# A change to a kernel

A Trainium2 kernel in raw Bass. Each change is traced through the code before it is run; then its result is given, and at the end why.

## The inputs

The reference program's inputs, by name, type and shape:

~~~text
L0_attn_x: float32 [4, 512, 256]
L0_attn_Wx: float32 [512, 256]
L0_attn_Wz: float32 [512, 256]
L0_attn_WB: float32 [8192, 256]
L0_attn_WC: float32 [8192, 256]
L0_attn_Wdt: float32 [64, 256]
L0_attn_Wlam: float32 [64, 256]
L0_attn_Wth: float32 [4096, 256]
L0_attn_A_log: float32 [64]
L0_attn_Bn_w: float32 [128]
L0_attn_Cn_w: float32 [128]
L0_attn_B_bias: float32 [64, 128]
L0_attn_C_bias: float32 [64, 128]
L0_attn_Wout: float32 [256, 512]
L0_ffn_Wr: float32 [64, 256]
L0_ffn_Wg: float32 [64, 256, 96]
L0_ffn_Wu: float32 [64, 256, 96]
L0_ffn_Wd: float32 [64, 96, 256]
~~~

## The kernel

This version passes the check below. Parts that the changes do not touch are left out, as marked.

~~~python
from contextlib import ExitStack, nullcontext
import numpy as np
import concourse.bass as bass
from concourse import mybir
F32 = mybir.dt.float32
F32R = mybir.dt.float32r
I32, U32 = mybir.dt.int32, mybir.dt.uint32
ALU = mybir.AluOpType
ACT = mybir.ActivationFunctionType
AX_X = mybir.AxisListType.X
P = 128
BATCH, SEQ, D = 4, 512, 256
SG = 2
KD = D // P
NE, NI, TOPK = 64, 96, 8
TT = SEQ // P
RT = SG * TT
NH2 = BATCH // SG
NBK = 2 * NE
NXG, NWD, NYS = 3, 4, 3
NI2 = 2 * NI
SLOTS = NBK * P
NH, HP, NS = 64, 8, 128
NP = NH // 2
CL = 64
NC = SEQ // CL
# ... lines 27 to 31 left out
BCW, THW = 4 * KD * P, KD * P
# ... lines 33 to 36 left out
class Signal:
    def __init__(self, every, ctx, nc, name, ahead=0, unit=1):
        self.sem, self.first, self.unit = ctx.enter_context(nc.semaphore(name)), 1 + ahead, unit
        every.append(self)
    def at(self, n):
        return n * self.unit + self.first
def split_matmul(e, dst, pairs, start, stop):
    n, c, ins = len(pairs) * 3, 0, None
# ... lines 45 to 50 left out
def build(nc, x_in, w_gu, w_down, w_router, w_att, w_x, w_z, w_dtl, w_dth, a_log, w_out, bias_in, norm_w_in,
          rank_in, ident_in, cst_in, out):
    with ExitStack() as ctx:
        signals = []
        def ev(name, ahead=0):
            return Signal(signals, ctx, nc, name, ahead)
        def arr(name):
            return Signal(signals, ctx, nc, name, unit=16)
        def soft(name):
            return Signal(signals, ctx, nc, name, ahead=-1, unit=16)
        def sb_in(c):
            return lambda name, shape, dt=F32: c.enter_context(nc.sbuf_tensor(name, shape, dt))
        bank = [ctx.enter_context(nc.psum_tensor(f"bank{i}", [P, SEQ], F32)) for i in range(8)]
        sb = sb_in(ctx)
        xs = sb("xs", [P, BATCH, KD, SEQ])
        xn = sb("xn", [P, KD, SEQ + 2])
        xh, xl = sb("xh", [P, KD, SEQ], F32R), sb("xl", [P, KD, SEQ], F32R)
        xc, sq = sb("xc", [P, KD, SEQ]), sb("sq", [P, KD, SEQ])
# ... lines 69 to 71 left out
        ident = sb("ident", [P, P])
# ... lines 73 to 80 stand in the diff
        constant = lambda n: cst[:, CST[n][0]:CST[n][0] + CST[n][1]]
# ... lines 82 to 87 stand in the diff
            std1, rstd1 = sb("std1", [P, TT]), sb("rstd1", [P, TT])
            lmax, wsum, wrec = sb("lmax", [P, RT]), sb("wsum", [P, RT]), sb("wrec", [P, RT])
# ... lines 90 to 101 stand in the diff
            wd = [sb(f"wd{i}", [NI, D]) for i in range(NWD)]
# ... lines 103 to 106 left out
            acc = [sb(f"acc{i}", [P, D]) for i in range(2)]
# ... lines 108 to 113 left out
        xd, yd = ([nc.dram_tensor(f"{n}{i}", [SLOTS, D], F32, kind="Internal").ap() for i in range(NH2)] for n in ("xd", "yd"))
        watt_dram = nc.dram_tensor("watt_dram", [NP, P, 2, ATW], F32R, kind="Internal").ap().bitcast(F32)
        attn_ctx = ctx
        sb = sb_in(attn_ctx)
# ... lines 118 to 122 left out
        sqt = sb("sqt", [P, 2, SEQ])
# ... lines 124 to 130 stand in the diff
        st = sb("st", [P, 32 * NC])
        ysb = sb("ysb", [P, TT, DIN])
        decay_t = sb("decay_t", [P, NC, NP, 2])
        dt_bc, al_bc = ([sb(f"{n}{i}", [P, SEQ]) for i in range(2)] for n in ("dt_bc", "al_bc"))
# ... lines 135 to 141 stand in the diff
        wdtl_sb = xbc[2][:, 0, 0:KD * 2 * NH].rearrange("p (k n) -> p k n", k=KD)
        wdth_sb = xbc[2][:, 1, 0:KD * NH].rearrange("p (k n) -> p k n", k=KD)
        neg_a = sb("neg_a", [NH, 1])
        bias = sb("bias", [P, NP, 4])
        norm_w = sb("norm_w", [P, 4])
        stdr = decay_t[0:8, :, :, :].rearrange("p k q a -> p (k q a)")
# ... lines 148 to 153 stand in the diff
        afr = ths
        dth = rot[0][0:NH, 0, :]
        alpha = rot[0][0:NH, 1, :]
# ... lines 157 to 167 left out
        row_dram = nc.dram_tensor("row_dram", [NP, 2, ROWW], F32, kind="Internal").ap()
# ... lines 169 to 175 stand in the diff
        e_mean, e_xc, e_sq, e_var, e_std, e_rstd, e_xn, e_xh, e_xl = (
            ev(n) for n in "e_mean e_xc e_sq e_var e_std e_rstd e_xn e_xh e_xl".split())
        e_lg, e_sub, e_ex, e_chain, e_mask, e_rank, e_tc, e_row = (
            ev(n) for n in "e_lg e_sub e_ex e_chain e_mask e_rank e_tc e_row".split())
        e_idx, e_owner, e_w8, e_xtT, e_xt = (ev(n) for n in "e_idx e_owner e_w8 e_xtT e_xt".split())
        e_xgT, e_xe, e_gu, e_sl, e_hh, e_hTm, e_hT, e_dn, e_ys = (
            ev(n) for n in "e_xgT e_xe e_gu e_sl e_hh e_hTm e_hT e_dn e_ys".split())
        e_cm, e_aT = ev("e_cm"), ev("e_aT")
        e_xo = ev("e_xo")
        def end_phase(e, n):
            e.drain().then_inc(e_phase.sem, 1)
            e.wait_ge(e_phase.sem, e_phase.at(5 * (n + 1)))
            e.nop(nofuse=True)
        def stream(s):
            if isinstance(s, int):
                return lambda k: xs[:, s, k, :]
            return lambda k: xs[:, bass.ds(s, 1), k, :].rearrange("p a t -> p (a t)")
# ... lines 193 to 195 left out
        def layernorm_pe(e, r, streams):
            runs = [(r + i, x) + LN_TILES[i] for i, x in enumerate(streams)]
            for r, x, xc, sq, xn, h, l, std, rstd, mb, vb in runs:
                for k in range(KD):
                    ins = e.matmul(mb[:, :], mean_w[:, :], x(k), start=k == 0, stop=k == KD - 1)
                ins.then_inc(e_mean.sem, 1)
            for r, x, xc, sq, xn, h, l, std, rstd, mb, vb in runs:
                e.wait_ge(e_sq.sem, e_sq.at(r + 1))
                for t in range(TT):
                    for k in range(KD):
                        ins = e.matmul(vb[:, t:t + 1], sq[:, k, t * P:(t + 1) * P], mean_w[:, 0:1], start=k == 0, stop=k == KD - 1)
                ins.then_inc(e_var.sem, 1)
            for r, x, xc, sq, xn, h, l, std, rstd, mb, vb in runs:
                e.wait_ge(e_rstd.sem, e_rstd.at(r + 1))
                for t in range(TT):
                    ins = e.matmul(mb[:, t * P:(t + 1) * P], rstd[:, t:t + 1].to_broadcast([P, P]), ident[:, :], start=True, stop=True)
                ins.then_inc(e_rb.sem, 1)
        def layernorm_dve(e, r, streams, b=None):
            runs = [(r + i, x) + LN_TILES[i] for i, x in enumerate(streams)]
            for r, x, xc, sq, xn, h, l, std, rstd, mb, vb in runs:
                e.wait_ge(e_mean.sem, e_mean.at(r + 1))
                for k in range(KD):
                    ins = e.tensor_tensor(xc[:, k, :], x(k), mb[:, :], ALU.subtract)
                ins.then_inc(e_xc.sem, 1)
            for r, x, xc, sq, xn, h, l, std, rstd, mb, vb in runs:
                e.wait_ge(e_std.sem, e_std.at(r + 1))
                e.reciprocal(rstd[:, :], std[:, :]).then_inc(e_rstd.sem, 1)
            for r, x, xc, sq, xn, h, l, std, rstd, mb, vb in runs:
                e.wait_ge(e_rb.sem, e_rb.at(r + 1))
                for k in range(KD):
                    e.tensor_tensor(xn[:, k, 0:SEQ], xc[:, k, :], mb[:, :], ALU.mult).then_inc(e_xn.sem, 1)
            for r, x, xc, sq, xn, h, l, std, rstd, mb, vb in runs if b is not None else ():
                for k in range(KD):
                    e.wait_ge(e_xh.sem, e_xh.at(KD * b + k + 1))
                    e.tensor_tensor(l[:, k, :], xn[:, k, 0:SEQ], h[:, k, :].bitcast(F32), ALU.subtract).then_inc(e_xl.sem, 1)
        def layernorm_act(e, r, streams, b=None):
            runs = [(r + i, x) + LN_TILES[i] for i, x in enumerate(streams)]
            for r, x, xc, sq, xn, h, l, std, rstd, mb, vb in runs:
                e.wait_ge(e_xc.sem, e_xc.at(r + 1))
                e.activation(sq[:, :, :], xc[:, :, :], ACT.Square).then_inc(e_sq.sem, 1)
            for r, x, xc, sq, xn, h, l, std, rstd, mb, vb in runs:
                e.wait_ge(e_var.sem, e_var.at(r + 1))
                e.activation(std[:, :], vb[:, 0:TT], ACT.Sqrt, bias=eps_ln[:, 0:1]).then_inc(e_std.sem, 1)
            for r, x, xc, sq, xn, h, l, std, rstd, mb, vb in runs if b is not None else ():
                for k in range(KD):
                    e.wait_ge(e_xn.sem, e_xn.at(KD * r + k + 1))
                    e.activation(h[:, k, :], xn[:, k, 0:SEQ], ACT.Copy).then_inc(e_xh.sem, 1)
# ... lines 243 to 245 left out
        xtb = [bank[6], bank[7], bank[2], bank[3]]
        xTb, gub, hTb, dnb, aTb = bank[0:2], bank[2:4], bank[4], bank[5:7], bank[7]
        half_streams = lambda h: [stream(h * SG + s) for s in range(SG)]
        per_half = lambda a, h, n: a[:, h * n:h * n + n] if isinstance(h, int) else a[:, bass.ds(h * n, n)]
        def route_pe(e, g, h, r):
            e.wait_ge(e_xt.sem, e_xt.at(4 * g))
            e.wait_ge(e_owner.sem, e_owner.at(g))
            layernorm_pe(e, r, half_streams(h))
            for s in range(SG):
                x = (xn, xn1)[s]
                e.wait_ge(e_xn.sem, e_xn.at(KD * (r + s + 1)))
                for t in range(TT):
                    for k in range(KD):
                        ins = e.matmul(lgb[:, (s * TT + t) * NE:(s * TT + t + 1) * NE], x[:, k, t * P:(t + 1) * P], wr_sb[:, k, :],
                                       start=k == 0, stop=k == KD - 1)
                ins.then_inc(e_lg.sem, 1)
            for p in range(4):
                x = (xn, xn1)[p // 2]
                for t in range(2):
                    for k in range(KD):
                        c = (p % 2) * 2 + t
                        ins = e.transpose(xtb[p][:, (t * KD + k) * P:(t * KD + k + 1) * P], x[:, k, c * P:(c + 1) * P], ident[:, :])
                ins.then_inc(e_xtT.sem, 1)
            e.wait_ge(e_mask.sem, e_mask.at(g + 1))
            e.matmul(rkb[:, :], before[:, :], chosen[:, :, :].rearrange("p t n -> p (t n)"), start=True, stop=False, skip_group_check=True)
            for t in range(RT - 1):
                n = RT - 1 - t
                e.matmul(rkb[:, (t + 1) * NE:].rearrange("p (t n) -> p t n", n=NE), every[:, :],
                         chosen[:, t, :].unsqueeze(1).to_broadcast([P, n, NE]), start=False, stop=t == RT - 2, skip_group_check=True)
            for t in range(RT):
                ins = e.matmul(cntb, every[:, :], chosen[:, t, :], start=t == 0, stop=t == RT - 1)
            ins.then_inc(e_rank.sem, 1)
            e.wait_ge(e_tc.sem, e_tc.at(g + 1))
            e.transpose(rowb, ecol[:, 0:1], ident[:, :]).then_inc(e_row.sem, 1)
        def route_act(e, g, h, r):
            layernorm_act(e, r, half_streams(h))
            e.wait_ge(e_sub.sem, e_sub.at(g + 1))
# ... lines 283 to 289 stand in the diff
                ins.then_inc(e_chain.sem, 1)
# ... lines 291 to 298 left out
            e.wait_ge(e_lg.sem, e_lg.at(SG * (g + 1)))
# ... lines 300 to 335 left out
            e.scalar_tensor_tensor(per_half(idx, h, RT * TOPK), slot[:, :], 4.0, fourth[:, :], ALU.mult, ALU.add).then_inc(e_idx.sem, 1)
            step(e.tensor_scalar(past[:, :], cumb[:, :], col[:, 0:1], None, ALU.is_le))
            e.tensor_reduce(ecol[:, :], past[:, :], AX_X, ALU.add).then_inc(e_tc.sem, 1)
            for k in range(TOPK):
# ... lines 340 to 342 left out
                if k == 0:
                    e.wait_ge(e_row.sem, e_row.at(g + 1))
                    e.tensor_scalar(per_half(owner, h, NBK), rowb, float(NE - 1), None, ALU.min).then_inc(e_owner.sem, 1)
            e.nop(nofuse=True).then_inc(e_w8.sem, 1)
# ... lines 347 to 352 stand in the diff
                e.wait_ge(e_idx.sem, e_idx.at(g + 1))
                e.wait_ge(e_xt.sem, e_xt.at(4 * (g + 1)))
                e.wait_ge(a_zf[h].sem, a_zf[h].at(8))
            for k in range(TOPK):
# ... lines 357 to 375 stand in the diff
                if u >= 2:
                    e.wait_ge(e_aT.sem, e_aT.at(u - 1))
                e.tensor_scalar(acc[u % 2][:, :], yk[:, k, :], w, None, ALU.mult).then_inc(e_cm.sem, 1)
            else:
# ... lines 380 to 393 stand in the diff
        def blocks_pe(e, c):
# ... lines 395 to 415 left out
            def h_in_rows(n):
                e.wait_ge(e_hh.sem, e_hh.at(B + n + 1))
                e.wait_ge(e_hT.sem, e_hT.at(B + n))
                e.transpose(hTb[0:NI, 0:P], hh[n % 2][:, :], ident[:, :]).then_inc(e_hTm.sem, 1)
            def down(n):
# ... lines 421 to 424 left out
                e.matmul(dnb[n % 2][:, 0:D], hT[n % 2][:, :], wd[n % NWD][:, :], start=True, stop=True).then_inc(e_dn.sem, 1)
            e.wait_ge(e_w8.sem, e_w8.at(NH2 * (c + 1)))
            e.wait_ge(e_xt.sem, e_xt.at(4 * NH2 * (c + 1)))
# ... lines 428 to 444 left out
        def blocks_act(e, c):
            B = c * LB
            def feature_rows(n):
# ... lines 448 to 450 left out
                e.activation(xgT[n % 2][:, :, :].rearrange("p k c -> p (k c)"), xTb[n % 2][:, 0:D], ACT.Copy).then_inc(e_xe.sem, 1)
# ... lines 452 to 459 left out
        def blocks_dve(e, c):
            B = c * LB
            def hidden(n):
# ... lines 463 to 465 left out
                e.tensor_tensor(hh[n % 2][:, :], sg[n % 2][:, :], gub[n % 2][:, NI:NI2], ALU.mult).then_inc(e_hh.sem, 1)
# ... lines 467 to 471 left out
            def y_out(n):
                e.wait_ge(e_dn.sem, e_dn.at(B + n + 1))
                f = (B + n) // 4
                if n % 4 == 0:
                    e.wait_ge(a_ys[f % NYS].sem, a_ys[f % NYS].at(f // NYS))
                e.tensor_copy(ys[f % NYS][:, n % 4, :], dnb[n % 2][:, 0:D]).then_inc(e_ys.sem, 1)
# ... lines 478 to 494 left out
        def blocks_sp(e, c):
            B = c * LB
            def owners(n):
                e.load(sp_regs, owner[0:1, n:n + 4])
                return [e.snap(v, min_val=0, max_val=NE - 1) for v in sp_regs]
# ... lines 500 to 506 stand in the diff
            def load_down(n, v):
                if B + n >= NWD:
                    e.wait_ge(e_dn.sem, e_dn.at(B + n - NWD + 1))
                e.dma_start(wd[n % NWD][:, :], w_down[bass.ds(v, 1), :, :].rearrange("a i d -> (a i) d")).then_inc(a_wd[n % NWD].sem, 16)
            def store_y(q):
                h, m, r = q // (NBK // 4), q % (NBK // 4), B // 4 + q
                e.wait_ge(e_ys.sem, e_ys.at(4 * (r + 1)))
                e.dma_start(by_four(yd[h], m), ys[r % NYS][:, :, :].rearrange("p b d -> p (b d)")).then_inc(a_ys[r % NYS].sem, 16)
            e.wait_ge(a_zf[1].sem, a_zf[1].at(8))
            e.wait_ge(e_owner.sem, e_owner.at(NH2 * (c + 1)))
# ... lines 517 to 519 left out
            if c == 0:
                e.wait_ge(e_w8.sem, e_w8.at(NH2))
            load_x(0)
            load_x(1)
            for n in range(LB + 4):
# ... lines 525 to 529 left out
                    store_y(n // 4 - 1)
# ... lines 531 to 562 stand in the diff
                e.dma_start(wgu[:, n], w_gu[:, n]).then_inc(a_wgu.sem, 16)
# ... lines 564 to 569 stand in the diff
                dst = xd[h].rearrange("(p b) d -> p (b d)", p=P)[:, i * n * D:(i + 1) * n * D]
                src = xg[2][:, 0:w, :].rearrange("p a d -> p (a d)").unsqueeze(1).to_broadcast([P, n // w, w * D])
                e.dma_start(dst.rearrange("p (b d) -> p b d", d=w * D), src).then_inc(a_zf[h].sem, 16)
# ... lines 573 to 588 left out
        e_S, e_sm, e_H, e_Y, e_yev = ev("e_S", 1), ev("e_sm"), ev("e_H", 2), ev("e_Y", 3), ev("e_yev")
# ... lines 590 to 599 left out
        def prep_pe(e, b, r):
            def inner(t):
                for k in range(KD):
                    ins = e.matmul(xbanks[t][:, :], xn[:, k, t * P:(t + 1) * P], wx_sb[:, k, :], start=k == 0, stop=k == KD - 1)
                ins.then_inc(e_p2.sem, 1)
            e.wait_ge(a_aw.sem, a_aw.at(6 * (b + 1)))
            for k in range(KD):
                ins = e.matmul(W[0][0:NH, :], wdth_sb[:, k, :], xn[:, k, 0:SEQ], start=k == 0, stop=k == KD - 1)
            for s in range(2):
                for t in range(TT):
                    for k in range(KD):
                        ins = e.matmul(W[1 + s][:, t * P:(t + 1) * P], xn[:, k, t * P + s:(t + 1) * P + s], wdtl_sb[:, k, :],
                                       start=k == 0, stop=k == KD - 1)
            ins.then_inc(e_p1.sem, 1)
            e.wait_ge(e_xl.sem, e_xl.at(KD * (b + 1)))
            A_pe(e, b * NP, 0, None if is_first(b) else (b - 1) * (NP // 2) + 1)
            inner(0)
            inner(1)
            ss_pe(e, b * NP, 0)
            A_pe(e, b * NP + 1, 1, None if is_first(b) else (b - 1) * (NP // 2) + 1)
            e.wait_ge(e_pd.sem, e_pd.at(b * PREP_STEPS + 3))
            inner(2)
            inner(3)
            ss_pe(e, b * NP + 1, 1)
            e.wait_ge(e_p4.sem, e_p4.at(b + 1))
            e.nop(nofuse=True)
            for k in range(NC):
                ins = e.matmul(W[2][CL:P, k * CL:(k + 1) * CL], dect[:, k * CL:(k + 1) * CL], ident[0:NH, 0:NH],
                               start=True, stop=True)
            ins.then_inc(e_p5.sem, 1)
            A_pe(e, b * NP + 2, 2, None if is_first(b) else (b - 1) * (NP // 2) + 2)
# ... lines 631 to 882 left out
        def A_dve(e, m, types):
            for ty in types:
                e.wait_ge(e_X.sem, e_X.at(4 * m + 2 * ty + 2))
                e.wait_ge(e_ssm.sem, e_ssm.at(2 * (m - 1) + ty + 1))
                e.tensor_tensor(sqs[:, ty, :], XBANK[1][:, :], sqt[:, ty, :], ALU.add).then_inc(e_sqs.sem, 1)
# ... lines 888 to 896 left out
        def R_sp(e, gm, par, cnt):
# ... lines 898 to 909 left out
            for a in range(2):
                src = rr_dram[par].rearrange("(g a) t -> a g t", a=2)[a:a + 1]
                e.dma_start(rr_bc[par][CL * a:CL * a + CL, :, :], src.to_broadcast([CL, 4, SEQ])).then_inc(a_rr[par].sem, 16)
        def F_dve1(e, n, j, cnt):
# ... lines 914 to 917 left out
            for ty, dst in ((0, e_xb), (1, e_xcc)):
                r = rr_bc[par][:, (j % 2) * 2 + ty, :]
                both = xbc[j][:, 2 * ty:2 * ty + 2, :]
                e.tensor_tensor(both, both, r.unsqueeze(1).to_broadcast([P, 2, SEQ]), ALU.mult).then_inc(dst.sem, 1)
        def F_dve2(e, n, j, cnt):
# ... lines 923 to 925 left out
            e.tensor_tensor_scan(dk, constant("shift_mask"), al_bc[j % 2][:, :], 0.0, ALU.add, ALU.mult).then_inc(e_D.sem, 1)
# ... lines 927 to 930 left out
            e.scalar_tensor_tensor(xwp[p2][:, :].rearrange("p (c w) -> p c w", w=PW), dend, constant("last_row"),
                                             x1p[j][:, :].rearrange("p (c w) -> p c w", w=PW), ALU.add, ALU.mult).then_inc(e_xw.sem, 1)
# ... lines 933 to 953 left out
        e_own, e_Dp = ev("e_own"), ev("e_Dp")
        def own_pool(e, n, q):
            blocks = lambda a: a.rearrange("p (c w) -> p c w", w=CL)
# ... lines 957 to 963 stand in the diff
            e.tensor_tensor(dks[j % 2], dks[j % 2], own, ALU.add).then_inc(e_Dp.sem, 1)
        def XP_act(e, n, j, q):
            e.wait_ge(e_Y.sem, e_Y.at(n - 3))
            for dst, src in ((x1p, x1),):
# ... lines 968 to 974 stand in the diff
# ... lines 975 to 993 left out
        def K_act(e, p, j):
            for eo in range(2):
                e.wait_ge(e_bte.sem, e_bte.at(2 * p + eo + 1))
                e.wait_ge(e_S.sem, e_S.at(p))
                e.activation(btr[:, eo, :], W[1 + eo][:, :], ACT.Copy).then_inc(e_bt.sem, 1)
# ... lines 999 to 1020 left out
# ... lines 1021 to 1029 stand in the diff
        def Y1_pe(e, p, j, yev):
# ... lines 1031 to 1047 left out
        def Y_dve(e, p, q4, n, nfr_done):
# ... lines 1049 to 1055 left out
            e.tensor_tensor(y4(ytmp), y4(YB[CL:P, :]), dec, ALU.mult).then_inc(e_ym.sem, 1)
# ... lines 1057 to 1099 left out
        def turn_act(e, b, it, first, last):
            N, Q, NB = b * NP + it * UN, it * UN, NP // UN
            for j in range(UN):
# ... lines 1103 to 1108 stand in the diff
                    XP_act(e, n + 1, j + 1, q + 1)
# ... lines 1110 to 1122 left out
        def turn_pool(e, b, it, first, last):
            N, Q, NB = b * NP + it * UN, it * UN, NP // UN
            for j in range(UN):
# ... lines 1126 to 1131 stand in the diff
                if is_first(b) and not last:
                    wb_split_pool(e, q + 4, j, it * 2 + j // 2 + 2)
# ... lines 1134 to 1137 left out
        def turn_dve(e, b, it, first, last):
            N, Q, NB = b * NP + it * UN, it * UN, NP // UN
            for j in range(UN):
# ... lines 1141 to 1158 left out
                if K:
# ... lines 1160 to 1165 stand in the diff
                    if last and j >= 2:
                        F_dve3(e, n, j, q, [1])
                    K_dve2(e, p, jp, b * NB + it + (j > 0))
# ... lines 1169 to 1223 left out
        def pairs_act(e, b):
# ... lines 1225 to 1237 left out
            z_act(e, b, 2)
# ... lines 1239 to 1244 stand in the diff
                    th_split_pool(e, i, i, None)
# ... lines 1246 to 1299 left out
        def tail_pe(e, b):
            e.wait_ge(e_sz.sem, e_sz.at(KI * (b + 1)))
            e.wait_ge(e_yev.sem, e_yev.at((b + 1) * (NP // UN)))
            for f in range(KI):
# ... lines 1304 to 1309 stand in the diff
                    ins = e.matmul(bank[4 + m][:, :], wo_sb[:, f, m * P:(m + 1) * P], gated[:, f, :], start=f == 0, stop=f == KI - 1)
                ins.then_inc(e_o.sem, 1)
        def tail_dve(e, b, s):
            e.wait_ge(e_Y.sem, e_Y.at((b + 1) * NP))
            for f in range(KI):
# ... lines 1315 to 1325 stand in the diff
            for v in signals[n::5]:
                if v.first:
                    e.sem_inc(v.sem, v.first)
        @block.tensor
        def _(e):
# ... lines 1331 to 1333 left out
            e.wait_ge(e_init.sem, e_init.at(3))
# ... lines 1335 to 1350 stand in the diff
            e.wait_ge(a_const.sem, a_const.at(NCONST))
            e.activation(before[:, :], rank_raw[:, 0:P], ACT.Copy)
            e.activation(every[:, :], rank_raw[:, P:2 * P], ACT.Copy)
            e.activation(col[:, :], rank_raw[:, 2 * P:], ACT.Copy).then_inc(e_init.sem, 1)
# ... lines 1355 to 1368 stand in the diff
            e.memset(mean_w[:, :], 1.0 / D)
# ... lines 1370 to 1372 left out
            e.memset(half_pi[:, :], float(np.pi / 2))
# ... lines 1374 to 1385 stand in the diff
            e.memset(xg[2][:, :, :], 0.0)
            e.memset(top[:, :, :], 0.0).then_inc(e_init.sem, 1)
# ... lines 1388 to 1403 stand in the diff
            sp_regs.extend(e.alloc_register(f"sp_owner{i}") for i in range(4))
            e.dma_start(rank_raw[:, :], rank_in).then_inc(a_const.sem, 16)
            e.dma_start(ident[:, :], ident_in).then_inc(a_const.sem, 16)
            e.dma_start(wr_sb[:, :, :], w_router).then_inc(a_const.sem, 16)
            e.dma_start(cst[:, :], cst_in).then_inc(a_const.sem, 16)
            for s in range(BATCH):
                e.dma_start(xs[:, s], seq_of(x_in, s)).then_inc(a_x.sem, 16)
            e.wait_ge(e_init.sem, e_init.at(3))
# ... lines 1412 to 1430 stand in the diff
    x = a["L0_attn_x"].transpose(0, 2, 1).reshape(BATCH, KD, P, SEQ).transpose(0, 2, 1, 3)
    gate_up = np.concatenate([a["L0_ffn_Wg"], a["L0_ffn_Wu"]], axis=2)
# ... lines 1433 to 1440 left out
    bias = np.concatenate([per_row(a["L0_attn_B_bias"]), per_row(a["L0_attn_C_bias"])], axis=2)
    nw = np.concatenate([np.tile(a[w].reshape(NS // 2, 2), (2, 1)) for w in ("L0_attn_Bn_w", "L0_attn_Cn_w")], axis=1)
# ... lines 1443 to 1452 stand in the diff
    arrays = {
# ... lines 1454 to 1482 left out
~~~

## The check

Each version is built for the chip and then run in the instruction-level simulator with its race detector on. The run must end, and the outputs must be finite and agree with the reference within bounds. A version can fail by a data race, a semaphore race, a deadlock, NaN or inf, wrong values, a read of memory that it has not written, or a refusal by the build. The simulator fills memory that was never written with NaN and refuses most reads of bytes that still belong to an earlier tile.

## Change 1, to the kernel above

~~~diff
--- before.py
+++ after.py
@@ -73,8 +73,8 @@
         wr_sb = sb("wr_sb", [P, KD, NE])
         CST = {}
         at_col = 0
-        for n, w in (("shift_mask", SEQ), ("diag_mask", SEQ), ("last_row", 1), ("head_mask", 32 * (NC - 1)),
-                     ("chunk_mask", P), ("one_hot", P + 6)):
+        for n, w in (("shift_mask", SEQ), ("diag_mask", CL), ("last_row", 1), ("head_mask", 4),
+                     ("chunk_mask", 2), ("one_hot", P + 6)):
             CST[n] = (at_col, w)
             at_col += w
         cst = sb("cst", [P, at_col])
@@ -82,6 +82,11 @@
         one_hot = constant("one_hot")
         before, every = sb("before", [P, P], F32R), sb("every", [P, P], F32R)
         col = sb("col", [P, 2])
+        idx = sb("idx", [P, NH2 * RT * TOPK], U32)
+        w8 = sb("w8", [P, NH2 * RT, TOPK])
+        owner = sb("owner", [1, NH2 * NBK], I32)
+        keep = sb("keep", [P, RT, D])
+        ic = [sb(f"ic{i}", [P, 1], U32) for i in range(2)]
         with ExitStack() as ffn_ctx:
             sb = sb_in(ffn_ctx)
             wgu = sb("wgu", [P, NE, KD, NI2])
@@ -90,12 +95,9 @@
             top, slot8 = sb("top", [P, RT, TOPK]), sb("slot8", [P, RT, TOPK])
             nblk, cumb, base, past = (sb(n, [P, NE]) for n in ("nblk", "cumb", "base", "past"))
             ecol = sb("ecol", [P, 1])
-            idx = sb("idx", [P, NH2 * RT * TOPK], U32)
-            w8 = sb("w8", [P, NH2 * RT, TOPK])
-            owner = sb("owner", [1, NH2 * NBK], I32)
-            xt = sb("xt", [P, NH2 * RT, D])
-            yk = xt[:, 0:RT, :]
-            rank_raw = xt[:, RT:, :].rearrange("p t d -> p (t d)")[:, 0:2 * P + 2]
+            xt = [keep, sb("xt1", [P, RT, D])]
+            yk = keep
+            rank_raw = xt[1][:, :, :].rearrange("p t d -> p (t d)")[:, 0:2 * P + 2]
             xg = [xh[:, :, :].bitcast(F32).rearrange("p k (b d) -> p (k b) d", d=D), xl[:, :, :].bitcast(F32).rearrange("p k (b d) -> p (k b) d", d=D),
                   sb("xg2", [P, 4, D])]
             slot, nth, fourth = (sb(n, [P, RT * TOPK]) for n in ("slot", "nth", "fourth"))
@@ -124,7 +126,7 @@
         sqs = sb("sqs", [P, 2, SEQ])
         btr = sb("btr", [P, 2, SEQ])
         x1 = sb("x1", [P, NH, TT, HP])
-        rho, cinv = sb("rho", [P, NH, TT]), sb("cinv", [P, TT, NH])
+        rho = sb("rho", [P, NH, TT])
         x1p = [sb(f"x1p{i}", [P, P]) for i in range(4)]
         xwp = [sb(f"xwp{i}", [P, P]) for i in range(2)]
         st_in = bank[7][:, 256:512]
@@ -135,7 +137,9 @@
         end_bc = [sb(f"end_bc{i}", [P, 32 * NC]) for i in range(4)]
         rr_bc = [sb(f"rr_bc{i}", [P, 4, SEQ]) for i in range(2)]
         wb, th = ([sb(f"{n}{i}", [P, 2, w], F32R) for i in range(2)] for n, w in (("wb", BCW), ("th", THW)))
-        wb_raw, th_raw = sb("wb_raw", [P, BCW]), sb("th_raw", [P, THW])
+        wb_raw, th_raw = keep[:, 0:4, :].rearrange("p t d -> p (t d)"), sb("th_raw", [P, D])
+        acc4, ykq = keep[:, 4:8, :], sb("ykq", [P, D])
+        stage = [ykq, th_raw]
         wx_sb = xbc[3][:, 0:KD, :]
         wz_sb = xbc[0][:, 0:KD, :]
         wo_sb = xbc[0][:, KD:, :].rearrange("p a b -> p (a b)").rearrange("p (f m) -> p f m", f=KI)
@@ -148,6 +152,7 @@
         rc_in, rc = sb("rc_in", [P, 32]), sb("rc", [P, 32])
         dks = [xc[:, i, :] for i in range(2)]
         m1, own = sq[:, 0, :], sq[:, 1, :]
+        cinv = sq[:, 0, 0:TT * NH].rearrange("p (t n) -> p t n", t=TT)
         one, cum = sb("one", [P, 1]), sb("cum", [P, SEQ])
         ones = one[:, :].to_broadcast([P, SEQ])
         ytmp = cum[0:CL, :]
@@ -169,7 +174,8 @@
         rr_dram = [nc.dram_tensor(f"rr_dram{i}", [8, SEQ], F32, kind="Internal").ap() for i in range(2)]
         a_const, a_x = arr("a_const"), arr("a_x")
         a_wgu, a_out = arr("a_wgu"), arr("a_out")
-        a_zf, a_sc = [arr(f"a_zf{i}") for i in range(NH2)], [soft(f"a_sc{i}") for i in range(NH2)]
+        a_zf, a_sc = [arr(f"a_zf{i}") for i in range(NH2)], soft("a_sc")
+        a_sp = [soft(f"a_sp{i}") for i in range(2)]
         a_xg, a_wd, a_ys = ([arr(f"{n}{i}") for i in range(c)] for n, c in (("a_xg", NXG), ("a_wd", NWD), ("a_ys", NYS)))
         a_yk = [soft(f"a_yk{i}") for i in range(TOPK)]
         e_init, e_phase = ev("e_init"), ev("e_phase")
@@ -283,7 +289,7 @@
             e.activation(ex[:, :, :], lg[:, :, :], ACT.Exp).then_inc(e_ex.sem, 1)
             for p in range(4):
                 e.wait_ge(e_xtT.sem, e_xtT.at(4 * g + p + 1))
-                e.activation(per_half(xt, h * 4 + p, 2).rearrange("p t d -> p (t d)"), xtb[p][:, :], ACT.Copy).then_inc(e_xt.sem, 1)
+                e.activation(xt[h][:, 2 * p:2 * p + 2, :].rearrange("p t d -> p (t d)"), xtb[p][:, :], ACT.Copy).then_inc(e_xt.sem, 1)
         def route_dve(e, g, h, r):
             n = [0]
             def step(ins, alone=False):
@@ -347,6 +353,12 @@
             assert n[0] <= CHAIN
             for _ in range(CHAIN - n[0]):
                 e.sem_inc(e_chain.sem, 1)
+        GI = {0: 0, 2: 1, 3: 2}
+        def scattered(e, h, c):
+            if h == 1:
+                e.wait_ge(a_sc.sem, a_sc.at(RT * TOPK * (c + 1)))
+            for i in range(2 if h == 0 else 0):
+                e.wait_ge(a_sp[i].sem, a_sp[i].at(RT * TOPK // 2 * (c + 1)))
         def scatter_pool(e, g, t):
             h = g % NH2
             if t == 0:
@@ -357,19 +369,19 @@
                 c = (h * RT + t) * TOPK + k
                 if h == 1:
                     e.wait_ge(e_hh.sem, e_hh.at((g - 1) * NBK + (t * TOPK + k) * 7 // 4))
-                e.indirect_dma_start(xd[h], bass.IndirectOffsetOnAxis(idx[:, c:c + 1], 0), xt[:, h * RT + t, :], None).then_inc(a_sc[h].sem, 16)
+                e.indirect_dma_start(xd[h], bass.IndirectOffsetOnAxis(idx[:, c:c + 1], 0), xt[h][:, t, :], None).then_inc((a_sp[k % 2] if h == 0 else a_sc).sem, 16)
         def gather_pool(e, g, t):
-            h = g % NH2
+            h, v = g % NH2, GI[g]
             if t == 0:
                 for i in range(NYS):
                     e.wait_ge(a_ys[i].sem, a_ys[i].at((NBK // 4 * (g + 1) - i + NYS - 1) // NYS))
-                e.wait_ge(a_sc[0].sem, a_sc[0].at(RT * TOPK * (g // NH2 + 1)))
+                scattered(e, 0, g // NH2)
             for k in range(TOPK):
                 c = (h * RT + t) * TOPK + k
-                e.wait_ge(e_cm.sem, e_cm.at((g * RT + t - 1) * TOPK + k + 1 if g + t else 0))
+                e.wait_ge(e_cm.sem, e_cm.at((v * RT + t - 1) * TOPK + k + 1 if v + t else 0))
                 e.indirect_dma_start(yk[:, k, :], None, yd[h], bass.IndirectOffsetOnAxis(idx[:, c:c + 1], 0)).then_inc(a_yk[k].sem, 16)
         def combine_dve(e, g, t, k):
-            h, u = g % NH2, g * RT + t
+            h, u = g % NH2, GI[g] * RT + t
             w = w8[:, h * RT + t, k:k + 1]
             e.wait_ge(a_yk[k].sem, a_yk[k].at(u + 1))
             if k == 0:
@@ -380,14 +392,14 @@
                 e.wait_ge(e_cm.sem, e_cm.at(u * TOPK + k))
                 e.scalar_tensor_tensor(acc[u % 2][:, :], yk[:, k, :], w, acc[u % 2][:, :], ALU.mult, ALU.add).then_inc(e_cm.sem, 1)
         def token_pe(e, g, t):
-            u = g * RT + t
+            u = GI[g] * RT + t
             e.wait_ge(e_cm.sem, e_cm.at((u + 1) * TOPK))
             e.wait_ge(e_xo.sem, e_xo.at(u))
             for m in range(KD):
                 ins = e.transpose(aTb[:, m * P:(m + 1) * P], acc[u % 2][:, m * P:(m + 1) * P], ident[:, :])
             ins.then_inc(e_aT.sem, 1)
         def token_dve(e, g, t):
-            u, s, c = g * RT + t, (g % NH2) * SG + t // TT, slice(t % TT * P, t % TT * P + P)
+            u, s, c = GI[g] * RT + t, (g % NH2) * SG + t // TT, slice(t % TT * P, t % TT * P + P)
             e.wait_ge(e_aT.sem, e_aT.at(u + 1))
             e.tensor_tensor(xs[:, s, :, c], xs[:, s, :, c], aTb[:, 0:D].rearrange("p (m c) -> p m c", m=KD), ALU.add).then_inc(e_xo.sem, 1)
         LB = NH2 * NBK
@@ -500,7 +512,7 @@
             def load_x(q):
                 h, m, r = q // (NBK // 4), q % (NBK // 4), B // 4 + q
                 if m == 0:
-                    e.wait_ge(a_sc[h].sem, a_sc[h].at(RT * TOPK * (c + 1)))
+                    scattered(e, h, c)
                 if r >= NXG:
                     e.wait_ge(e_xgT.sem, e_xgT.at(4 * (r - NXG + 1)))
                 e.dma_start(xg[r % NXG][:, :, :].rearrange("p b d -> p (b d)"), by_four(xd[h], m)).then_inc(a_xg[r % NXG].sem, 16)
@@ -531,32 +543,35 @@
                 if n % 4 == 0 and n + 8 < LB:
                     load_x(n // 4 + 2)
         def ffn_pe(e, c, r):
-            with e.Fori(0, NH2) as h:
+            for h in range(c, NH2):
                 route_pe(e, h + NH2 * c, h, h * SG + r)
             blocks_pe(e, c)
-            for t in range(RT):
+            for t in range(RT if c else 0):
                 token_pe(e, NH2 * c + 1, t)
         def ffn_act(e, c, r):
-            with e.Fori(0, NH2) as h:
+            for h in range(c, NH2):
                 route_act(e, h + NH2 * c, h, h * SG + r)
             blocks_act(e, c)
         def ffn_dve(e, c, r):
-            with e.Fori(0, NH2) as h:
+            for h in range(c, NH2):
                 route_dve(e, h + NH2 * c, h, h * SG + r)
             blocks_dve(e, c)
-            for t in range(RT):
+            for t in range(RT if c else 0):
                 for k in range(TOPK):
                     combine_dve(e, NH2 * c + 1, t, k)
                 token_dve(e, NH2 * c + 1, t)
         def ffn_pool(e, c):
-            for t in range(RT):
+            for t in range(RT if c == 0 else 0):
                 scatter_pool(e, NH2 * c, t)
             for t in range(RT):
                 scatter_pool(e, NH2 * c + 1, t)
             for t in range(RT):
                 gather_pool(e, NH2 * c, t)
-            for t in range(RT):
+            for t in range(RT if c else 0):
                 gather_pool(e, NH2 * c + 1, t)
+            if c == 0:
+                for i in range(NYS):
+                    e.wait_ge(a_ys[i].sem, a_ys[i].at((NBK // 4 * NH2 - i + NYS - 1) // NYS))
         def ffn_sp(e, c):
             for i in range(4):
                 n = slice(i * NE // 4, (i + 1) * NE // 4)
@@ -564,6 +579,53 @@
             if c == 0:
                 zero_fill_sp(e, 1, 1)
             blocks_sp(e, c)
+        e_gc, e_ic, e_az, e_tk, e_xst = (ev(n) for n in "e_gc e_ic e_az e_tk e_xst".split())
+        a_gk = soft("a_gk")
+        gathers = lambda b: isinstance(b, int)
+        def index_pool(e, n, q, j, first):
+            c = bass.ds(first + q, 1) if not isinstance(first + q, int) else slice(first + q, first + q + 1)
+            e.tensor_copy(ic[j % 2][:, :], idx[:, c]).then_inc(e_ic.sem, 1)
+            e.wait_ge(e_ic.sem, e_ic.at(n + 1))
+            e.nop(nofuse=True)
+        def gather_turn_pool(e, b, n, q, j):
+            e.wait_ge(e_gc.sem, e_gc.at(n))
+            e.nop(nofuse=True)
+            index_pool(e, n, q, j, RT * TOPK + b * NP)
+            e.indirect_dma_start(ykq[:, :], None, yd[1], bass.IndirectOffsetOnAxis(ic[j % 2][:, 0:1], 0)).then_inc(a_gk.sem, 16)
+        def gather_turn_dve(e, b, n, q, it, j):
+            tile = bass.ds(it >> 1, 1) if not isinstance(it, int) else slice(it >> 1, (it >> 1) + 1)
+            w = w8[:, :, :].rearrange("p t k -> p (t k)")
+            c = RT * TOPK + b * NP + q
+            w = w[:, c:c + 1] if isinstance(c, int) else w[:, bass.ds(c, 1)]
+            acc = acc4[:, tile, :].rearrange("p a d -> p (a d)")
+            e.wait_ge(e_az.sem, e_az.at(b + 1))
+            e.wait_ge(a_gk.sem, a_gk.at(n + 1))
+            e.nop(nofuse=True)
+            e.scalar_tensor_tensor(acc, ykq[:, :], w, acc, ALU.mult, ALU.add).then_inc(e_gc.sem, 1)
+        def tokens_pe(e, b):
+            e.wait_ge(e_gc.sem, e_gc.at((b + 1) * NP))
+            for t in range(TT):
+                for m in range(KD):
+                    c = (t % 2 * KD + m) * P
+                    ins = e.transpose(bank[6 + t // 2][:, c:c + P], acc4[:, t, m * P:(m + 1) * P], ident[:, :])
+            ins.then_inc(e_tk.sem, 1)
+        def tokens_dve(e, b):
+            e.wait_ge(e_tk.sem, e_tk.at(b + 1))
+            for i in range(2):
+                x = xs[:, SG + b, :, i * 2 * P:(i + 1) * 2 * P].rearrange("p m (t c) -> p m t c", t=2)
+                e.tensor_tensor(x, x, bank[6 + i][:, :].rearrange("p (t m c) -> p m t c", t=2, m=KD), ALU.add)
+        def stage_act(e, b, n, q, it, j):
+            tile = (b - SG) * TT + (it >> 1)
+            e.wait_ge(a_sp[j % 2].sem, a_sp[j % 2].at(RT * TOPK // 2 + (b - SG) * (NP // 2) + it * 2 + j // 2))
+            e.nop(nofuse=True)
+            e.activation(stage[j % 2][:, :], keep[:, bass.ds(tile, 1), :].rearrange("p a d -> p (a d)"), ACT.Copy).then_inc(e_xst.sem, 1)
+        def scatter_turn_pool(e, b, n, q, it, j):
+            e.wait_ge(a_sp[j % 2].sem, a_sp[j % 2].at(RT * TOPK // 2 + (b - SG) * (NP // 2) + it * 2 + j // 2))
+            e.nop(nofuse=True)
+            index_pool(e, n, q, j, (b - SG) * NP)
+            e.wait_ge(e_xst.sem, e_xst.at(n - SG * NP + 1))
+            e.nop(nofuse=True)
+            e.indirect_dma_start(xd[0], bass.IndirectOffsetOnAxis(ic[j % 2][:, 0:1], 0), stage[j % 2][:, :], None).then_inc(a_sp[j % 2].sem, 16)
         def zero_fill_sp(e, h, w):
             n = SLOTS // P // 8
             for i in range(8):
@@ -957,7 +1019,7 @@
             r = rho[:, bass.ds(2 * q, 2) if not isinstance(q, int) else slice(2 * q, 2 * q + 2), :].rearrange("p a t -> p (a t)")
             e.wait_ge(e_Dp.sem, e_Dp.at(n))
             e.nop(nofuse=True)
-            e.tensor_tensor(blocks(own), blocks(constant("diag_mask")), r.unsqueeze(2).to_broadcast([P, 2 * TT, CL]), ALU.mult).then_inc(e_own.sem, 1)
+            e.tensor_tensor(blocks(own), constant("diag_mask").unsqueeze(1).to_broadcast([P, 2 * TT, CL]), r.unsqueeze(2).to_broadcast([P, 2 * TT, CL]), ALU.mult).then_inc(e_own.sem, 1)
         def D_pool(e, n, j):
             e.wait_ge(e_own.sem, e_own.at(n + 1))
             e.wait_ge(e_xw.sem, e_xw.at(n + 1))
@@ -968,7 +1030,7 @@
                 v = src[:, bass.ds(2 * q, 2) if not isinstance(q, int) else slice(2 * q, 2 * q + 2), :, :]
                 for k in range(2):
                     o = dst[j % 4][:, :].rearrange("p (c k d) -> p c k d", c=2 * TT, k=2)[:, :, k, :]
-                    in_chunk = constant("chunk_mask")[:, k * HP:k * HP + 1]
+                    in_chunk = constant("chunk_mask")[:, k:k + 1]
                     ins = e.activation(o, v.rearrange("p a t d -> p (a t) d"), ACT.Copy, scale=in_chunk)
             ins.then_inc(e_xp.sem, 1)
         def K1_pe(e, p, j, with_F, with_T):
@@ -1021,9 +1083,9 @@
         def K_dve2(e, p, j, cnt):
             e.wait_ge(e_S.sem, e_S.at(p + 1))
             e.wait_ge(e_Y.sem, e_Y.at(p))
-            v = lambda a: a.rearrange("p (c k) -> p c k", k=NC)[:, :, 1:NC]
+            v = lambda a: a.rearrange("p (c d k) -> p c d k", d=HP, k=NC)[:, :, :, 1:NC]
             e.tensor_tensor(v(st_in), v(W[3][:, 0:256]),
-                                      constant("head_mask").rearrange("p (c k) -> p c k", k=NC - 1), ALU.mult).then_inc(e_sm.sem, 1)
+                                      constant("head_mask").unsqueeze(2).unsqueeze(3).to_broadcast([P, 4, HP, NC - 1]), ALU.mult).then_inc(e_sm.sem, 1)
             e.wait_ge(e_sm.sem, e_sm.at(p + 1))
             e.wait_ge(a_end[j % 4].sem, a_end[j % 4].at(2 * cnt))
             e.tensor_tensor_scan(st[:, :], end_bc[j % 4][:, :], st_in, 0.0, ALU.mult, ALU.add).then_inc(e_H.sem, 1)
@@ -1103,6 +1165,8 @@
                 n, q, p, jp = N + j, Q + j, N + j - 1, (j - 1) % UN
                 T, A, SS, RG, K = in_turn(j, first, last)
                 gm = b * (NP // 2) + it * 2 + j // 2
+                if not gathers(b):
+                    stage_act(e, b, n, q, it, j)
                 if A:
                     A_act(e, n + 3, j + 3, [0])
                 if T:
@@ -1126,6 +1190,10 @@
                 n, q, p, jp = N + j, Q + j, N + j - 1, (j - 1) % UN
                 T, A, SS, RG, K = in_turn(j, first, last)
                 gm = b * (NP // 2) + it * 2 + j // 2
+                if gathers(b):
+                    gather_turn_pool(e, b, n, q, j)
+                else:
+                    scatter_turn_pool(e, b, n, q, it, j)
                 D_pool(e, n, j)
                 if T:
                     own_pool(e, n + 1, q + 1)
@@ -1160,6 +1228,8 @@
                     K_dve1(e, p, jp)
                 if RG:
                     R_dve(e, gm + 1)
+                if gathers(b):
+                    gather_turn_dve(e, b, n, q, it, j)
                 if not early:
                     F_dve3(e, n, j, q, [0])
                 if K:
@@ -1239,6 +1309,8 @@
             z_act(e, b, 3)
         def pairs_pool(e, b):
             N, NB, G = b * NP, NP // UN, b * (NP // 2)
+            if gathers(b):
+                e.memset(acc4, 0.0).then_inc(e_az.sem, 1)
             if is_first(b):
                 for i in range(2):
                     wb_split_pool(e, i, i, None)
@@ -1304,6 +1376,8 @@
                 for t in range(TT):
                     ins = e.transpose(bank[f][:, t * P:(t + 1) * P], ysb[:, t, f * P:(f + 1) * P], ident[:, :])
                 ins.then_inc(e_yT.sem, 1)
+            if gathers(b):
+                tokens_pe(e, b)
             e.wait_ge(e_gt.sem, e_gt.at(KI * (b + 1)))
             for m in range(KD):
                 for f in range(KI):
@@ -1315,11 +1389,14 @@
                 e.wait_ge(e_sz.sem, e_sz.at(KI * b + f + 1))
                 e.wait_ge(e_yT.sem, e_yT.at(KI * b + f + 1))
                 e.tensor_tensor(gated[:, f, :], silu_z[f], bank[f][:, :], ALU.mult).then_inc(e_gt.sem, 1)
+            if gathers(b):
+                tokens_dve(e, b)
             for m in range(KD):
                 e.wait_ge(e_o.sem, e_o.at(KD * b + m + 1))
                 e.tensor_tensor(stream(s)(m), stream(s)(m), bank[4 + m][:, :], ALU.add)
         NCONST = 4
         LNF = NH2 * SG
+        ln_run = lambda scan: LNF if scan < SG else LNF + SG
         seq_of = lambda a, n: a[n:n + 1, :, :, :].rearrange("a p k t -> (a p) k t")
         block = ctx.enter_context(nc.Block())
         def start_signals(e, n):
@@ -1335,16 +1412,19 @@
             e.wait_ge(a_x.sem, a_x.at(BATCH))
             ffn_pe(e, 0, 0)
             end_phase(e, 0)
-            for first in (True, False):
-                with (nullcontext(0) if first else e.Fori(1, BATCH)) as b:
-                    layernorm_pe(e, b + LNF, [stream(b)])
-                    e.wait_ge(e_xn.sem, e_xn.at(KD * (b + LNF + 1)))
-                    prep_pe(e, b, b + LNF)
+            for scan in range(SG + 1):
+                if scan == SG:
+                    route_pe(e, NH2, 0, LNF + SG)
+                    end_phase(e, SG + 1)
+                with (nullcontext(scan) if scan < SG else e.Fori(SG, BATCH)) as b:
+                    layernorm_pe(e, b + ln_run(scan), [stream(b)])
+                    e.wait_ge(e_xn.sem, e_xn.at(KD * (b + ln_run(scan) + 1)))
+                    prep_pe(e, b, b + ln_run(scan))
                     pairs_pe(e, b)
                     tail_pe(e, b)
-                    end_phase(e, b + 1)
+                    end_phase(e, b + 1 + scan // SG)
             ffn_pe(e, 1, LNF + BATCH)
-            end_phase(e, BATCH + 1)
+            end_phase(e, BATCH + 2)
         @block.scalar
         def _(e):
             start_signals(e, 1)
@@ -1355,14 +1435,17 @@
             e.wait_ge(e_init.sem, e_init.at(3))
             ffn_act(e, 0, 0)
             end_phase(e, 0)
-            for first in (True, False):
-                with (nullcontext(0) if first else e.Fori(1, BATCH)) as b:
-                    layernorm_act(e, b + LNF, [stream(b)], b)
+            for scan in range(SG + 1):
+                if scan == SG:
+                    route_act(e, NH2, 0, LNF + SG)
+                    end_phase(e, SG + 1)
+                with (nullcontext(scan) if scan < SG else e.Fori(SG, BATCH)) as b:
+                    layernorm_act(e, b + ln_run(scan), [stream(b)], b)
                     prep_act(e, b)
                     pairs_act(e, b)
-                    end_phase(e, b + 1)
+                    end_phase(e, b + 1 + scan // SG)
             ffn_act(e, 1, LNF + BATCH)
-            end_phase(e, BATCH + 1)
+            end_phase(e, BATCH + 2)
         @block.gpsimd
         def _(e):
             start_signals(e, 2)
@@ -1374,12 +1457,14 @@
             e.memset(eps_ln[:, :], EPS_LN).then_inc(e_init.sem, 1)
             ffn_pool(e, 0)
             end_phase(e, 0)
-            for first in (True, False):
-                with (nullcontext(0) if first else e.Fori(1, BATCH)) as b:
+            for scan in range(SG + 1):
+                if scan == SG:
+                    end_phase(e, SG + 1)
+                with (nullcontext(scan) if scan < SG else e.Fori(SG, BATCH)) as b:
                     pairs_pool(e, b)
-                    end_phase(e, b + 1)
+                    end_phase(e, b + 1 + scan // SG)
             ffn_pool(e, 1)
-            end_phase(e, BATCH + 1)
+            end_phase(e, BATCH + 2)
         @block.vector
         def _(e):
             start_signals(e, 3)
@@ -1388,16 +1473,19 @@
             e.wait_ge(e_init.sem, e_init.at(3))
             ffn_dve(e, 0, 0)
             end_phase(e, 0)
-            for first in (True, False):
-                with (nullcontext(0) if first else e.Fori(1, BATCH)) as b:
-                    layernorm_dve(e, b + LNF, [stream(b)], b)
+            for scan in range(SG + 1):
+                if scan == SG:
+                    route_dve(e, NH2, 0, LNF + SG)
+                    end_phase(e, SG + 1)
+                with (nullcontext(scan) if scan < SG else e.Fori(SG, BATCH)) as b:
+                    layernorm_dve(e, b + ln_run(scan), [stream(b)], b)
                     e.wait_ge(a_aw.sem, a_aw.at(6 * (b + 1)))
                     prep_dve(e, b)
                     pairs_dve(e, b)
                     tail_dve(e, b, b)
-                    end_phase(e, b + 1)
+                    end_phase(e, b + 1 + scan // SG)
             ffn_dve(e, 1, LNF + BATCH)
-            end_phase(e, BATCH + 1)
+            end_phase(e, BATCH + 2)
         @block.sync
         def _(e):
             start_signals(e, 4)
@@ -1412,19 +1500,21 @@
             zero_fill_sp(e, 0, 4)
             ffn_sp(e, 0)
             end_phase(e, 0)
-            for first in (True, False):
-                with (nullcontext(0) if first else e.Fori(1, BATCH)) as b:
+            for scan in range(SG + 1):
+                if scan == SG:
+                    end_phase(e, SG + 1)
+                with (nullcontext(scan) if scan < SG else e.Fori(SG, BATCH)) as b:
                     attn_load_sp(e, b)
                     early_sp(e, b)
                     prep_sp(e, b)
                     pairs_sp(e, b)
-                    end_phase(e, b + 1)
+                    end_phase(e, b + 1 + scan // SG)
             ffn_sp(e, 1)
             for s in range(BATCH):
-                e.wait_ge(e_xo.sem, e_xo.at(NH2 * RT + (s // SG * SG + SG) * TT))
+                e.wait_ge(e_xo.sem, e_xo.at(RT + (s // SG * SG + SG) * TT))
                 e.dma_start(seq_of(out, s), xs[:, s]).then_inc(a_out.sem, 16)
             e.wait_ge(a_out.sem, a_out.at(BATCH))
-            end_phase(e, BATCH + 1)
+            end_phase(e, BATCH + 2)
 def feature_major(w):
     return np.ascontiguousarray(w.reshape(-1, P, w.shape[1]).transpose(1, 0, 2))
 def arrays_of(a):
@@ -1443,10 +1533,10 @@
     by_parity = lambda v: v.reshape(NP, 2, -1).transpose(1, 0, 2).reshape(NH, -1)
     t = np.arange(SEQ) % CL
     shift = (t[None] == p[:, None] % CL + 1).astype(np.float32)
-    diag = (t[None] == p[:, None] % CL).astype(np.float32)
+    diag = (t[None, :CL] == p[:, None] % CL).astype(np.float32)
     last = (p % CL == CL - 1).astype(np.float32)[:, None]
-    head = (p[:, None, None, None, None] // CL == np.arange(2)[None, None, :, None, None]) * np.ones((P, 2, 2, HP, NC - 1))
-    chunk = (p[:, None, None, None] // CL == np.arange(2)[None, None, :, None]) * np.ones((P, 2 * TT, 2, HP))
+    head = p[:, None] // CL == np.tile(np.arange(2), 2)[None]
+    chunk = p[:, None] // CL == np.arange(2)[None]
     one_hot = np.zeros((P, P + 6))
     one_hot[p, 6 + p // CL] = 1.0
     cst = np.concatenate([v.reshape(P, -1) for v in (shift, diag, last, head, chunk, one_hot)], axis=1)
~~~

### Trace

1. The diff in order.
- CST: `diag_mask` 512 to 64 columns, `head_mask` 224 to 4, `chunk_mask` 128 to 2.
- `idx`, `w8`, `owner` leave `ffn_ctx`; `keep` [P,8,256] and `ic0/ic1` are new outside it. `xt` becomes `[keep, xt1]`, and `yk` is `keep`.
- `cinv` moves into `sq[:, 0, 0:256]`. `wb_raw` becomes `keep[:,0:4]`, `acc4` is `keep[:,4:8]`, `ykq` is new, and `stage = [ykq, th_raw]`.
- Semaphores: one `a_sc`, two `a_sp`, then `e_gc`, `e_ic`, `e_az`, `e_tk`, `e_xst`, `a_gk`.
- `GI` renumbers combines. Half 1's gather of FFN 0 moves into scans 0 and 1, and half 0's scatter of FFN 1 into scans 2 and 3.
- `tokens_pe/dve` use banks 6 and 7. Masks broadcast. Routing g=2 stands between scans 1 and 2. Phase and layernorm numbers shift, and the output waits change.

2. Masks. Old head values depend on the second of two size-2 axes, so over c=0..3 they are 0,1,0,1, as `np.tile(np.arange(2), 2)` gives. `v` splits 256 as 4·8·8 and takes k=1..7, so output and PSUM input are [P,4,8,7]; the mask has the same shape with zero steps. That is three free dimensions, one PSUM input and one SBUF input. `diag` repeats every 64 columns, so the broadcast over 8 blocks equals the old row. `chunk[:, k:k+1]` is the old value at column k·8. These agree.

3. Phase numbers: 0; scans 0 and 1 give 1, 2; routing gives SG+1=3; scans 2 and 3 give `b + 1 + 1` = 4, 5; the last is 6. All five engines have each one. Layernorm runs: 0..3, then 4, 5, routing 6, 7, scans 8, 9, and FFN 1 with h=1: 2+8=10, 11. No gap.

4. Combine counts. GI gives g=0 u=0..7, g=2 u=8..15, g=3 u=16..23. `e_cm` runs at 8u+k, and `a_yk[k].at(u+1)` matches one gather per k per tile. The output waits are `e_xo.at(8+8)` for streams 0, 1 and `at(8+16)` for 2, 3: the totals after g=2 and g=3. Streams 2, 3 got FFN 0 from `tokens_dve` two phases or more before. g=1 never indexes GI, since its loops run only when c is 1.

5. Do the gathers in scans 0 and 1 race on `ykq`, `ic` or `acc4`? Turn n waits `e_gc.at(n)`, so DVE has read gather n-1. Then `ic[j%2]` is copied, `e_ic.at(n+1)` awaited and the gather issued. DVE waits `a_gk.at(n+1)`. For n=0, 1 and 63 exactly one gather is in flight. The accumulator's read of its previous value is ordered through that loop, and `e_az.at(b+1)` covers the Pool memset. `acc4` rows 4..7 are disjoint from `wb_raw` rows 0..3. Columns: 64+32b+q against tile it>>1 = q//8, stream 2+b. This closes.

6. Could that loop deadlock? Pool turn n waits for DVE turn n-1, which waits for Pool's gather of turn n-1, placed before `D_pool`. The printed pieces show no demand by DVE turn n-1 on Pool turn n. The omitted bodies of the turn functions cannot be checked.

7. `tokens_pe` fills bank 6 with t=0,1 and bank 7 with t=2,3 at column (t%2·2+m)·128; `tokens_dve` reads "(t m c)" the same way. `tail_pe` first waits `e_sz` and `e_yev` for the whole scan, and the tail otherwise uses banks 0..5. `st_in` in bank 7 is consumed before the last Y. `e_gc.at(32(b+1))` covers acc4.

8. Scatters in scans 2 and 3. FFN 0 leaves each `a_sp` at 32 DMAs. Turn n waits 32+(b-2)·16+it·2+j//2. At b=2, it=0, j=0 that is 32; at b=3, it=7, j=3 it is 32+16+14+1=63. Scatter n waits for scatter n-2, so each `a_sp` has at most one DMA in flight. `stage_act` waits the same value before it overwrites `stage[j%2]`, and Pool waits `e_xst.at(n-63)` before reading it. Final totals are 64 each, which `scattered(e, 0, 1)` demands: 32·2. Inside the scans this holds.

9. Who waits for the last two? The last waits within scan 3 are at 62 for j=2 and 63 for j=3: scatters 124 and 125. Scatters 126 and 127 are issued from `ykq` and `th_raw`, bringing the counts to 64, and no turn follows. Then Pool runs `end_phase(e, b + 1 + scan // SG)`: `e.drain().then_inc`. The drain waits for the engine to go idle; by the Trainium skill's DMA page the transfer has landed only at the full completion increment, for which no wait on `a_sp` stands here. `a_sp` is a new name, so no unchanged omitted line can wait on it, and the only printed waits at 64 are in `scattered`.

10. What memory is read? `ykq` and `th_raw` are made with `sb = sb_in(attn_ctx)` after the `with ExitStack() as ffn_ctx` block ended, so they reuse addresses of the FFN region (`wgu`, the routing tensors, `xt1` and so on). The reuse is deliberate: FFN and attention alternate by phase. FFN 1 begins right after phase 5. SP issues the `wgu` loads before `blocks_sp`, and `load_x(0)` with `scattered` comes only later. ACT and DVE run `route_act` and `route_dve` for g=3 with no wait on `a_sp`. Pool's own wait stands in `gather_pool`, after all of `scatter_pool`.

11. Can the alias miss every early write? `wgu` takes 64·2·192·4 = 98304 bytes at the region's start, followed by routing tensors and the 8 KiB `xt1`. The printed attention tensors up to `th_raw` and `ykq` sum to some 83 KiB: 16 KiB `rr_bc`, 16 KiB `wb`, 8 each for `x1`, `ysb` and the broadcasts, the rest smaller. The four `xbc` tensors, whose shape is not printed, add more. That falls in late `wgu` or among the following tensors, most of which are written without an `a_sp` wait. The exact address is not printed, so a harmless neighbour such as `xg2` is possible but not likely. Contrast FFN 0, where the diff adds a Pool wait on all `a_ys` stores before its phase ends; the scan side has no such explicit wait.

12. Remaining: `cinv` shares bytes with `m1`; its uses are in omitted lines. The meaning of `is_first(1)` with an int, and attention tensors set only once before routing g=2, are omitted too. Net attention growth is about 3 KiB with the total not formable.

13. Weighing: masks, counts, phases and gather turns close. The fault feared is the pair of scatter DMAs 126 and 127, on which no `a_sp` wait stands at the phase's end, reading `stage` while FFN 1 reuses those bytes. Nothing orders the two sides by a wait on `a_sp`, so a data race is the forecast, softened only by the unseen layout.

Verdict before the run: it fails with a data race (chance of passing: 24 in 100).

### Result

The version passed the check. It also gave the right result on a Trainium2 chip.

## Why change 1 passed

A near version failed with a semaphore race:

~~~text
SemaphoreRace: Activation (I-23755) waits for semaphore $106 a_sc0 >= 1040, which can be met by Pool (I-27785) (incremented it to 1040) and also by Pool (I-27825) (incremented it to 1056): on hardware the wait may pass after either.
~~~

From that version to this one (the hunks that bear on the fault; 2 others are left out):

~~~diff
--- before.py
+++ after.py
@@ -175,5 +175,6 @@
         a_const, a_x = arr("a_const"), arr("a_x")
         a_wgu, a_out = arr("a_wgu"), arr("a_out")
-        a_zf, a_sc = [arr(f"a_zf{i}") for i in range(NH2)], [soft(f"a_sc{i}") for i in range(NH2)]
+        a_zf, a_sc = [arr(f"a_zf{i}") for i in range(NH2)], soft("a_sc")
+        a_sp = [soft(f"a_sp{i}") for i in range(2)]
         a_xg, a_wd, a_ys = ([arr(f"{n}{i}") for i in range(c)] for n, c in (("a_xg", NXG), ("a_wd", NWD), ("a_ys", NYS)))
         a_yk = [soft(f"a_yk{i}") for i in range(TOPK)]
@@ -354,4 +355,9 @@
                 e.sem_inc(e_chain.sem, 1)
         GI = {0: 0, 2: 1, 3: 2}
+        def scattered(e, h, c):
+            if h == 1:
+                e.wait_ge(a_sc.sem, a_sc.at(RT * TOPK * (c + 1)))
+            for i in range(2 if h == 0 else 0):
+                e.wait_ge(a_sp[i].sem, a_sp[i].at(RT * TOPK // 2 * (c + 1)))
         def scatter_pool(e, g, t):
             h = g % NH2
@@ -364,5 +370,5 @@
                 if h == 1:
                     e.wait_ge(e_hh.sem, e_hh.at((g - 1) * NBK + (t * TOPK + k) * 7 // 4))
-                e.indirect_dma_start(xd[h], bass.IndirectOffsetOnAxis(idx[:, c:c + 1], 0), xt[h][:, t, :], None).then_inc(a_sc[h].sem, 16)
+                e.indirect_dma_start(xd[h], bass.IndirectOffsetOnAxis(idx[:, c:c + 1], 0), xt[h][:, t, :], None).then_inc((a_sp[k % 2] if h == 0 else a_sc).sem, 16)
         def gather_pool(e, g, t):
             h, v = g % NH2, GI[g]
@@ -507,5 +513,5 @@
                 h, m, r = q // (NBK // 4), q % (NBK // 4), B // 4 + q
                 if m == 0:
-                    e.wait_ge(a_sc[h].sem, a_sc[h].at(RT * TOPK * (c + 1)))
+                    scattered(e, h, c)
                 if r >= NXG:
                     e.wait_ge(e_xgT.sem, e_xgT.at(4 * (r - NXG + 1)))
@@ -611,14 +617,14 @@
         def stage_act(e, b, n, q, it, j):
             tile = (b - SG) * TT + (it >> 1)
-            e.wait_ge(a_sc[0].sem, a_sc[0].at(RT * TOPK - 1 + n - SG * NP))
+            e.wait_ge(a_sp[j % 2].sem, a_sp[j % 2].at(RT * TOPK // 2 + (b - SG) * (NP // 2) + it * 2 + j // 2))
             e.nop(nofuse=True)
             e.activation(stage[j % 2][:, :], keep[:, bass.ds(tile, 1), :].rearrange("p a d -> p (a d)"), ACT.Copy).then_inc(e_xst.sem, 1)
-        def scatter_turn_pool(e, b, n, q, j):
-            e.wait_ge(a_sc[0].sem, a_sc[0].at(RT * TOPK - 1 + n - SG * NP))
+        def scatter_turn_pool(e, b, n, q, it, j):
+            e.wait_ge(a_sp[j % 2].sem, a_sp[j % 2].at(RT * TOPK // 2 + (b - SG) * (NP // 2) + it * 2 + j // 2))
             e.nop(nofuse=True)
             index_pool(e, n, q, j, (b - SG) * NP)
             e.wait_ge(e_xst.sem, e_xst.at(n - SG * NP + 1))
             e.nop(nofuse=True)
-            e.indirect_dma_start(xd[0], bass.IndirectOffsetOnAxis(ic[j % 2][:, 0:1], 0), stage[j % 2][:, :], None).then_inc(a_sc[0].sem, 16)
+            e.indirect_dma_start(xd[0], bass.IndirectOffsetOnAxis(ic[j % 2][:, 0:1], 0), stage[j % 2][:, :], None).then_inc(a_sp[j % 2].sem, 16)
         def zero_fill_sp(e, h, w):
             n = SLOTS // P // 8
~~~

The riskiest place is the recycling of `stage[j % 2]` in scans 2 and 3, where two scatters may be in flight.

In the near version both incremented `a_sc[0]`. `soft` gives `at(n)` = 16n, so 1040 is `at(65)`, the wait `RT * TOPK - 1 + n - SG * NP` at turn 2. It was meant to show that turn 0's scatter had finished. Turn 1's scatter waited only for `at(64)`, so both were in flight and either could supply the increment. The message says so: 1040 by one Pool instruction, 1056 by another.

This version keeps one semaphore per stage buffer: `a_sp[j % 2]`. Scatter n waits for scatter n-2 on it, at 32 + (b-2)·16 + it·2 + j//2, so one increment alone meets each wait. FFN 0 leaves 32 on each, because `scatter_pool` also alternates by `k % 2`, and `scattered` asks for full totals of 32 and 64.

The deciding rule is in the message, and the Trainium skill's DMA page agrees: two DMAs in flight must not share a semaphore when a wait counts only one of them and the other's increment is ordered neither after that wait nor after the increments it counts. The kernel before change 1 had many scatters in flight on `a_sc[h]`, but its printed waits took only full totals.

The trace in hindsight. Step 8 had the deciding argument, "each `a_sp` has at most one DMA in flight". Steps 10 and 11 went wrong: from no `a_sp` wait at phase 5 they made a race at an address never formed. Step 11 stopped at some 83 KiB. `xbc[j][:, 2 * ty:2 * ty + 2, :]` shows four rows of 512 floats, 8 KiB each, 32 KiB for four. If buffers are laid out in code order from the same start, `th_raw` begins at 117760 bytes or later, past the 98304 of `wgu`.

"Most of which are written without an `a_sp` wait" was also assumed. `load_x(0)` calls `scattered(e, h, c)`, which waits for both totals of 64 before any `xd` load, so the block tensors fed by it follow the last scatters. Step 13's "Nothing orders the two sides" is therefore false for those tensors. Between the last scatters and FFN 1 stand Pool's `e.drain()` and the `e_phase` wait of all five engines; the addresses are not printed. The simulator reported no such race.

Step 9's "62 for j=2" is wrong: 32 + 16 + 14 + 1 is 63 for both.

To carry over. When a change lets two DMAs be in flight and waits part-way through their count, check that each increment a wait does not count is ordered after that wait or after the increments it counts; a semaphore for each buffer's DMA, with one in flight on it at a time, is one way. Before calling a reused address a race, add up the offsets and follow the waits upstream of the new writers.
